# A change to a kernel

A Trainium2 kernel in raw Bass. Each change is traced through the code before it is run; then its result is given, and at the end why.

## The inputs

From the reference program:

~~~python
kernel_name = 'mk_adaln_d2_jaxref_r8_d8c63c'
~~~

The reference program's inputs, by name, type and shape:

~~~text
L0_attn_x: float32 [16, 256, 128]
L0_attn_Wattn: float32 [128, 384]
L0_attn_battn: float32 [384]
L0_attn_Wproj: float32 [128, 128]
L0_attn_bproj: float32 [128]
L0_attn_embk: float32 [128, 8]
L0_attn_embv: float32 [128, 8]
L0_ffn_gate_w: float32 [128, 8]
L0_ffn_c_fc: float32 [8, 128, 512]
L0_ffn_fc_bias: float32 [8, 1, 512]
L0_ffn_c_proj: float32 [8, 512, 128]
L0_ffn_proj_bias: float32 [8, 1, 128]
L0_c: float32 [16, 128]
L0_wmod: float32 [128, 768]
L1_attn_wq: float32 [128, 128]
L1_attn_bq: float32 [128]
L1_attn_wk: float32 [128, 128]
L1_attn_bk: float32 [128]
L1_attn_wv: float32 [128, 128]
L1_attn_bv: float32 [128]
L1_attn_wo: float32 [128, 128]
L1_attn_bo: float32 [128]
L1_attn_wi1: float32 [64, 128]
L1_attn_bi1: float32 [64]
L1_attn_wi2: float32 [1, 64]
L1_attn_bi2: float32 [1]
L1_ffn_Wr: float32 [128, 8]
L1_ffn_br: float32 [8]
L1_ffn_Wi: float32 [8, 128, 512]
L1_ffn_bi: float32 [8, 512]
L1_ffn_Wg: float32 [8, 128, 512]
L1_ffn_bg: float32 [8, 512]
L1_ffn_Wo: float32 [8, 512, 128]
L1_ffn_bo: float32 [8, 128]
L1_ffn_gamma: float32 [8, 128]
L1_ffn_beta: float32 [8, 128]
L1_c: float32 [16, 128]
L1_wmod: float32 [128, 768]
~~~

## The kernel

This version passes the check below. Parts that the changes do not touch are left out, as marked.

~~~python
from contextlib import ExitStack
import concourse.bass as bass
from concourse import mybir
ALU = mybir.AluOpType
ACT = mybir.ActivationFunctionType
AX = mybir.AxisListType
F32 = mybir.dt.float32
I32 = mybir.dt.int32
U32 = mybir.dt.uint32
BF16 = mybir.dt.bfloat16
P = 128
B, T, C, H = 16, 256, 128, 16
HD = C // H
NTOK = B * T
NT = NTOK // P
# ... lines 16 to 25 left out
E = 8
def view(ap, offset, dims):
    return bass.AP(ap.tensor, ap.offset + offset, [list(ap.ap[0])] + dims)
def wait(eng, sem, value):
    if isinstance(value, int) and value <= 0:
        return
    eng.wait_ge(sem, value)
def phase_semaphore(nc, k, name):
    sem = nc.alloc_semaphore(name)
# ... lines 35 to 41 left out
class Chain:
    def __init__(self, eng, sem):
        self.eng, self.sem, self.n = eng, sem, 0
    def __call__(self, ins):
        self.n += 1
        ins.then_inc(self.sem, 1)
        self.eng.wait_ge(self.sem, self.n)
def norm_phase(nc, k, name, layer, which, beside, r=None):
    shift_i, scale_i = 3 * which, 3 * which + 1
    with ExitStack() as ctx:
        def sb(n, s, dt=F32):
            return ctx.enter_context(nc.sbuf_tensor(n + name, s, dt))
        def sem(n):
            return phase_semaphore(nc, k, n + name)
# ... lines 56 to 68 left out
        block = ctx.enter_context(nc.Block())
# ... lines 70 to 138 left out
        def _(act):
            for n in range(NCH + (3 if r else 2)):
# ... lines 141 to 144 left out
                if 1 <= n <= NCH and n % 2 == 0:
# ... lines 146 to 148 left out
                    for j in range(4):
                        t = 4 * c + j
                        m = act.activation(normed[:, c % 3, j * P:(j + 1) * P], ps_in[:, c % 3, j * P:(j + 1) * P], ACT.Identity,
                                           scale=rstd[:, t:t + 1], bias=shift[:, t:t + 1])
                    m.then_inc(norm_act, 1)
                if 2 <= n < NCH + 2:
                    c = n - 2
                    act.wait_ge(back, c + 1)
                    for s in range(CH // T):
                        b = c * (CH // T) + s
                        m = act.activation(k.hT[:, b * T:(b + 1) * T], ps_out[:, c % 2, s * T:(s + 1) * T], ACT.Identity,
                                           scale=k.mod[:, layer, scale_i, b:b + 1], bias=k.mod[:, layer, shift_i, b:b + 1])
# ... lines 161 to 175 left out
def spread(sp, a, b, paced=None):
    for z in range(2):
        for t in range(TB):
            if paced and t % 4 == 0:
                sp.wait_ge(paced, NP * (b - 2) + 2 * z + t // 4 + 1)
            at = 64 * z + HD * t
# ... lines 182 to 193 left out
def open_phase(nc, d, k, a):
    with ExitStack() as ctx:
        def sb(n, s, dt=F32):
            return ctx.enter_context(nc.sbuf_tensor(n, s, dt))
        def sem(n):
            return phase_semaphore(nc, k, n)
# ... lines 200 to 220 left out
        pool_step, dve_step = sem("pool_step0"), sem("dve_step0")
        exp_ready, silu_ready, cond_turned, cond_copied, mod_ready, mod_done = (
            sem(n) for n in ("exp_ready", "silu_ready", "cond_turned", "cond_copied", "mod_ready", "mod_done"))
# ... lines 224 to 229 left out
        block = ctx.enter_context(nc.Block())
# ... lines 231 to 392 left out
        def _(act):
            def modulate(n):
# ... lines 395 to 397 left out
                for s in range(CH // T):
                    b = n * (CH // T) + s
                    m = act.activation(k.hT[:, b * T:(b + 1) * T], ps_h[:, n % 2, s * T:(s + 1) * T], ACT.Identity,
                                       scale=k.mod[:, 0, 1, b:b + 1], bias=k.mod[:, 0, 0, b:b + 1])
# ... lines 402 to 405 left out
            for i in range(NCH + 3):
                if i < NCH:
                    act.wait_ge(var_ready, i + 1)
                    act.activation(std[:, 4 * i:4 * i + 4], moments[:, 4 * i:4 * i + 4, 1], ACT.Sqrt,
                                   bias=k.eps[:, 0:1]).then_inc(std_ready, 1)
                if 1 <= i <= EARLY:
# ... lines 412 to 414 left out
                    for j in range(4):
                        t = 4 * n + j
                        m = act.activation(normed[:, n % 2, j * P:(j + 1) * P], x_rows[:, t, :], ACT.Identity,
                                           scale=rstd[:, t:t + 1], bias=shift[:, t:t + 1])
# ... lines 419 to 500 left out
def rel_attention_phase(nc, k, a):
    with ExitStack() as ctx:
        def sb(n, s, dt=F32):
            return ctx.enter_context(nc.sbuf_tensor(n, s, dt))
        def sem(n):
            return phase_semaphore(nc, k, n)
# ... lines 507 to 525 left out
        block = ctx.enter_context(nc.Block())
# ... lines 527 to 530 left out
        def place(m):
# ... lines 532 to 558 left out
        def _(sp):
            for b in range(2, B):
                if b % 2 == 0:
                    sp.wait_ge(a.q_out[b // 2], 16)
                sp.wait_ge(a.rel_ready, b - 1)
                spread(sp, a, b, score)
# ... lines 565 to 612 left out
        def _(pe):
            def scores(m):
# ... lines 615 to 628 left out
                for s in range(2):
                    for hp in range(2):
                        for i in range(4):
                            for z in range(2):
                                tile = 4 * (2 * j + s) + i
                                near = slice(max(0, TB * tile - NREL), TB * (tile + 1))
                                at = T + TB * z - TB * tile
# ... lines 636 to 772 left out
        def _(act):
# ... lines 774 to 777 left out
            def copy(m):
                j, t = m % NP, turns(m)
                for unit in units(m):
                    act.wait_ge(turned, t + 1)
                    for row, to, n, ch, s in unit:
                        act.activation(probT[to:to + n, store(m, ch), :, (2 * j + s) % 4, :],
                                       ps_t[row:row + n, t % 2, :].rearrange("p (g c) -> p g c", g=GROUPS),
                                       ACT.Copy).then_inc(copied, 1)
                    t += 1
            def copy_rel(m):
                act.wait_ge(rel_done, m + 1)
                wait(act, rel_masked, m - 2)
                act.activation(rel_raw[:, m % 3, :], ps_r[:, 0:T], ACT.Copy).then_inc(rel_copied, 1)
            def gate(b):
                act.wait_ge(projd, b + 1)
                wait(act, added, b - 1)
                act.activation(upd[:, b % 2, :], ps_y[:, 0, :], ACT.Identity, scale=k.mod[:, 0, 2, b:b + 1],
                               bias=a.gate_bias[:, b:b + 1]).then_inc(gated, 1)
# ... lines 796 to 806 left out
KEPT = max(1, int(T * 0.3))
def sparse_loads(sp, d, a):
    def column(name, n):
# ... lines 810 to 813 left out
    sp.dma_start(a.bq[:, :], column("L1_attn_bq", P), allow_slow_non_contiguous=True).then_inc(a.w_in, 16)
    sp.dma_start(a.bo[:, :], column("L1_attn_bo", P), allow_slow_non_contiguous=True).then_inc(a.w_in, 16)
    sp.dma_start(a.bi1[:, :], column("L1_attn_bi1", C // 2), allow_slow_non_contiguous=True).then_inc(a.w_in, 16)
# ... lines 817 to 824 left out
def middle_phase(nc, k, r, a):
    with ExitStack() as ctx:
        def sb(n, s, dt=F32):
            return ctx.enter_context(nc.sbuf_tensor(n, s, dt))
        def sem(n):
            return phase_semaphore(nc, k, n)
# ... lines 831 to 833 left out
        before = sb("before", [P, 2, T])
        got, rows_in = r.got, r.rows_in
        part = sb("part", [P, 3, 4, C])
        both = sb("both", [P, 2, 4, C])
# ... lines 838 to 853 left out
        part_ready, both_ready, combined, added = sem("part_ready"), sem("both_ready"), sem("combined"), sem("added0")
# ... lines 855 to 857 left out
        w_turned, w_copied, wi2_ready, pool_step = sem("w_turned1"), sem("w_copied1"), sem("wi2_ready"), sem("pool_step_m")
        q_ready, kv_ready, hid_ready, imp_ready = sem("q_ready1"), sem("kv_ready1"), sem("hid_ready1"), sem("imp_ready1")
        q_copied, kv_copied, hid_copied, imp_copied = sem("q_copied1"), sem("kv_copied1"), sem("hid_copied1"), sem("imp_copied1")
        col_turned, col_ready, ranked, bq_ready = sem("col_turned"), sem("col_ready"), sem("ranked"), sem("bq_ready")
        block = ctx.enter_context(nc.Block())
# ... lines 863 to 866 left out
        def _(sp):
            for n in range(LEAD, NCH):
                choice_rows(sp, k, r, n)
        @block.gpsimd
        def _(pool):
            step = Chain(pool, pool_step)
            step(pool.memset(before[:, :, :], -TINY))
            step(pool.affine_select(out=before[:, :, :], in_=before[:, :, :], compare_op=ALU.is_gt, fill=0.0, base=0,
                                    pattern=[[P, 2], [-1, T]], channel_multiplier=1))
            step(pool.memset(a.head_mask[:, :], 1.0))
            for p in range(4):
                m = a.head_mask[4 * HD * p:4 * HD * (p + 1), :]
                step(pool.affine_select(out=m, in_=m, compare_op=ALU.is_ge, fill=0.0, base=0,
                                        pattern=[[-HD, 4]], channel_multiplier=1))
                step(pool.affine_select(out=m, in_=m, compare_op=ALU.is_ge, fill=0.0, base=HD - 1,
                                        pattern=[[HD, 4]], channel_multiplier=-1))
            pool.iota(a.places[:, :], [[1, KEPT]], base=0, channel_multiplier=0,
                      allow_small_or_imprecise_dtypes=True).then_inc(const_ready, 1)
        @block.tensor
        def _(pe):
# ... lines 887 to 930 left out
            pe.transpose(ps_kv[:, 0:C // 2], a.wi1_rows[:, :], k.ident[0:C // 2, 0:C // 2]).then_inc(w_turned, 1)
# ... lines 932 to 952 left out
        def _(act):
            def weigh(n):
                act.wait_ge(rows_in[n], 16 * TOPK)
                wait(act, both_ready, 4 * (n - 2))
                for j in range(4):
                    t = 4 * n + j
                    act.activation(part[:, n % 3, j, :], got[:, 0, t, :], ACT.Copy, scale=r.weight[:, t:t + 1]).then_inc(part_ready, 1)
            def deviation(n):
                act.wait_ge(var_ready, n + 1)
                act.activation(std[:, 4 * n:4 * n + 4], moments[:, 4 * n:4 * n + 4, 1], ACT.Sqrt,
                               bias=k.eps[:, 0:1]).then_inc(std_ready, 1)
            def normalize(n):
                act.wait_ge(shift_ready, n + 1)
                wait(act, back, n - 1)
                for j in range(4):
                    t = 4 * n + j
                    m = act.activation(normed[:, n % 2, j * P:(j + 1) * P], ps_in[:, n % 2, j * P:(j + 1) * P], ACT.Identity,
                                       scale=rstd[:, t:t + 1], bias=shift[:, t:t + 1])
                m.then_inc(norm_done, 1)
            def modulate(n):
                act.wait_ge(back, n + 1)
                wait(act, kv_ready, 2 * (n - 1))
                for s in range(CH // T):
                    b = n * (CH // T) + s
                    m = act.activation(hT[:, n % 2, s * T:(s + 1) * T], ps_out[:, s * T:(s + 1) * T], ACT.Identity,
                                       scale=k.mod[:, 1, 1, b:b + 1], bias=k.mod[:, 1, 0, b:b + 1])
                m.then_inc(h_ready, 1)
            def rectify(n):
                act.wait_ge(hid_ready, n + 1)
                wait(act, imp_ready, n - 1)
                act.activation(hid[:, n % 2, :], ps_i[0:C // 2, :], ACT.Relu, bias=a.bi1[:, 0:1]).then_inc(hid_copied, 1)
            def queries(n):
                act.wait_ge(q_ready, n + 1)
                act.activation(a.qT[:, n * CH:(n + 1) * CH], ps_q[:, :], ACT.Identity, scale=QK_SCALE,
                               bias=a.bq[:, 0:1]).then_inc(q_copied, 1)
            def importance(n):
                act.wait_ge(imp_ready, n + 1)
                act.activation(imp_row[:, n * CH:(n + 1) * CH], ps_i[:, :], ACT.Identity, bias=a.bi2[:, 0:1]).then_inc(imp_copied, 1)
            act.wait_ge(w_turned, 1)
            act.activation(w_T[:, :], ps_q[:, 0:3 * C], ACT.Copy).then_inc(w_copied, 1)
            act.activation(a.wo_T[:, :], ps_q[:, 3 * C:4 * C], ACT.Copy).then_inc(w_copied, 1)
            act.activation(wi1_T[:, :], ps_kv[:, 0:C // 2], ACT.Copy).then_inc(w_copied, 1)
# ... lines 995 to 1011 left out
        def _(dve):
# ... lines 1013 to 1030 left out
            def weigh(n):
                wait(dve, combined, n - 1)
                for j in range(4):
                    t = 4 * n + j
                    dve.wait_ge(part_ready, t + 1)
                    dve.scalar_tensor_tensor(out=both[:, n % 2, j, :], in0=got[:, 1, t, :], scalar=r.weight[:, NT + t:NT + t + 1],
                                             in1=part[:, n % 3, j, :], op0=ALU.mult, op1=ALU.add).then_inc(both_ready, 1)
            def invert(n):
                c = slice(4 * n, 4 * n + 4)
                dve.wait_ge(std_ready, n + 1)
                dve.reciprocal(rstd[:, c], std[:, c]).then_inc(rstd_ready, 1)
# ... lines 1042 to 1049 left out
            def rank(n):
# ... lines 1051 to 1055 left out
                wait(dve, ranked, n)
# ... lines 1057 to 1062 left out
                m.then_inc(ranked, 1)
            dve.tensor_scalar(wi2_rep[:, :], k.ones[0:C // 2, :], a.wi2[:, 0:1], None, ALU.mult).then_inc(wi2_ready, 1)
# ... lines 1065 to 1087 left out
def flat_pieces():
    pieces = []
    for h in range(4):
        r = 0
        while r < KEPT:
            c, at = divmod(KEPT * h + r, P)
# ... lines 1094 to 1097 left out
def sparse_attention_phase(nc, k, a):
    with ExitStack() as ctx:
        def sb(n, s, dt=F32):
            return ctx.enter_context(nc.sbuf_tensor(n, s, dt))
        def sem(n):
            return phase_semaphore(nc, k, n)
# ... lines 1104 to 1126 left out
        block = ctx.enter_context(nc.Block())
# ... lines 1128 to 1134 left out
        def _(sp):
            sp.wait_ge(values_clear, 1)
            for b in range(B):
                sp.wait_ge(v_ready, b + 1)
                wait(sp, gated, b - 2)
                for h, r, n, c, at in pieces:
                    sp.dma_start(view(v_flat[at:at + n, b % 3, c, :, :], HD * h, [[4 * HD, 4], [1, HD]]),
                                 view(v_rows[r:r + n, b % 2, :], HD * h, [[4 * HD, 4], [1, HD]])).then_inc(v_in[b % 2], 16)
# ... lines 1143 to 1207 left out
        def _(dve):
            def shift(m):
                s = view(ps_s[:, 0, :], 0, [[CH, 4], [KEPT, 4], [1, KEPT]])
                dve.wait_ge(score, m + 1)
                dve.tensor_reduce(neg_max[:, m % 2, :, :], s, AX.X, ALU.max, negate=True).then_inc(maxed, 1)
# ... lines 1213 to 1216 left out
            def row_sums(m):
                dve.wait_ge(expd, m + 1)
                dve.tensor_reduce(row_sum[:, m // 2 % 2, m % 2, :], prob[:, m % 2, :, :, :].rearrange("p g h r -> p (g h) r"),
                                  AX.X, ALU.add).then_inc(summed, 1)
            def invert(b):
                dve.wait_ge(summed, 2 * (b + 1))
                dve.reciprocal(row_inv[:, b % 2, :, :], row_sum[:, b % 2, :, :]).then_inc(inv_ready, 1)
# ... lines 1224 to 1237 left out
        def _(act):
            def split_values(b):
# ... lines 1240 to 1242 left out
                act.activation(k_rows[:, b % 2, :], ps_g[:, k_at:k_at + KEPT], ACT.Copy).then_inc(k_copied, 1)
                if b >= 2:
                    act.wait_ge(v_in[b % 2], 16 * len(pieces) * (b // 2))
                act.activation(v_rows[:, b % 2, :], ps_g[0:KEPT, v_at:v_at + C], ACT.Copy).then_inc(v_ready, 1)
# ... lines 1247 to 1250 left out
            def copy(m):
                b, u = m // 2, m % 2
                for c in range(CHUNKS):
                    t, n = CHUNKS * m + c, flat_rows(c)
                    act.wait_ge(turned, t + 1)
                    act.activation(probT[0:n, b % 2, c, :, u * P:(u + 1) * P],
                                   ps_t[0:n, t % 2, :].rearrange("p (g q) -> p g q", g=4), ACT.Copy).then_inc(copied, 1)
            def copy_inv(b):
                act.wait_ge(y_done, b + 1)
                act.activation(inv_y[:, :], ps_y[:, 1, :], ACT.Copy).then_inc(inv_copied, 1)
            def gate(b):
                act.wait_ge(projd, b + 1)
                wait(act, added, b - 1)
                act.activation(upd[:, b % 2, :], ps_y[:, 0, :], ACT.Identity, scale=k.mod[:, 1, 2, b:b + 1],
                               bias=a.gate_bias[:, b:b + 1]).then_inc(gated, 1)
# ... lines 1266 to 1315 left out
TOPK = 2
FF = 4 * C
FK = FF // P
# ... lines 1319 to 1321 left out
SC = NTOK * TOPK // P + E - 1
PAIR_TILES = (SC - E) // 2
XTILES = PAIR_TILES + SC - 2 * PAIR_TILES
# ... lines 1325 to 1328 left out
KT = TOPK * NT
def route_tables(nc, k, r, name, gate_w, gate_b, weights):
    r.w_in, r.const_ready, pool_step = (phase_semaphore(nc, k, n + name) for n in ("w_in", "const_ready", "pool_step"))
    r.rows_act, r.rows_dve, r.h_stored = (phase_semaphore(nc, k, n + name) for n in ("rows_act", "rows_dve", "h_stored"))
    r.tables_in = phase_semaphore(nc, k, "tables_in" + name)
    r.loads = 16 if gate_b is None else 32
    def beside(block):
        @block.sync
        def _(sp):
            sp.dma_start(r.w[:, :], gate_w).then_inc(r.w_in, 16)
            if gate_b is not None:
                sp.dma_start(r.bias[:, :], bass.AP(gate_b.tensor, 0, [[0, P], [1, E]])).then_inc(r.w_in, 16)
            for f, (_, b) in enumerate(weights.fc):
                for g in range(FK):
                    sp.dma_start(r.fc_biases[:, :, f, g], b[:, g * P:(g + 1) * P].rearrange("e p -> p e"),
                                 allow_slow_non_contiguous=True).then_inc(r.tables_in, 16)
            for i, t in enumerate(weights.rows):
                sp.dma_start(r.out_rows[:, i, :, :], bass.AP(t.tensor, 0, [[0, P], [1, E * C]])).then_inc(r.tables_in, 16)
            for n in range(NCH):
                sp.wait_ge(r.rows_act, n + 1)
                sp.wait_ge(r.rows_dve, n + 1)
                sp.dma_start(k.h_dram.rearrange("(n p) c -> p n c", p=P)[:, 4 * n:4 * n + 4, :],
                             r.rows[:, 4 * n:4 * n + 4, 0:C]).then_inc(r.h_stored, 16)
        @block.gpsimd
        def _(pool):
            step = Chain(pool, pool_step)
            def count(out, pattern, base=0, channel_multiplier=0):
                step(pool.iota(out, pattern, base=base, channel_multiplier=channel_multiplier,
                               allow_small_or_imprecise_dtypes=True))
            step(pool.memset(r.later[:, :], 0.0))
            step(pool.affine_select(out=r.later[:, :], in_=r.later[:, :], compare_op=ALU.is_gt, fill=-1.0, base=0,
                                    pattern=[[1, P]], channel_multiplier=-1))
            count(r.prio[:, :], [[-1, E]], base=E)
# ... lines 1362 to 1374 stand in the diff
            return ctx.enter_context(nc.sbuf_tensor(n + name, s, dt))
        def sem(n):
            return phase_semaphore(nc, k, n + name)
        logit = r.rows[:, :, C:C + E]
        hit = sb("hit", [P, TOPK, NT, E])
        eq = sb("eq", [P, NT, E])
        top = sb("top", [P, TOPK, NT])
        best = sb("best", [P, NT])
        gap = sb("gap", [P, NT])
# ... lines 1384 to 1390 stand in the diff
        past, past_odd = sb("past", [P, E]), sb("past_odd", [P, E])
        bound, top_half = sb("bound", [P, E]), sb("top_half", [P, 1])
        start, last = sb("start", [P, E]), sb("last", [P, E])
        late = sb("late", [P, KT, E])
        past_all = sb("past_all", [P, XTILES])
        more = sb("more", [P, E, MAXH])
# ... lines 1397 to 1417 stand in the diff
            sp.wait_ge(r.h_stored, 16 * NCH)
        @block.tensor
        def _(pe):
            pe.wait_ge(r.const_ready, 1)
            pe.wait_ge(hit_ready, 1)
            h = hit[:, :, :, :].rearrange("p c t e -> p (c t e)")
            pe.matmul(ps[:, 0, :], later[:, :], h, start=True, stop=False)
            pe.wait_ge(upto_ready, 1)
# ... lines 1426 to 1450 stand in the diff
            def over_e(v, n=NT):
                return view(v, 0, [[1, n], [0, E]])
            def for_all(v, n=NT):
                return view(v, 0, [[0, n], [1, E]])
            dve.wait_ge(r.rows_act, NCH)
            dve.wait_ge(r.const_ready, 1)
            dve.wait_ge(r.w_in, r.loads)
            if biased:
                step(dve.tensor_tensor(logit[:, :, :], logit[:, :, :], for_all(bias[:, :]), ALU.add))
            for c in range(TOPK):
                step(dve.tensor_reduce(top[:, c, :], logit[:, :, :], AX.X, ALU.max))
                step(dve.tensor_tensor(eq[:, :, :], logit[:, :, :], over_e(top[:, c, :]), ALU.is_equal))
                step(dve.tensor_tensor(eq[:, :, :], eq[:, :, :], for_all(prio[:, :]), ALU.mult))
                step(dve.tensor_reduce(best[:, :], eq[:, :, :], AX.X, ALU.max))
                step(dve.tensor_tensor(hit[:, c, :, :], eq[:, :, :], over_e(best[:, :]), ALU.is_equal))
                if c == 0:
                    step(dve.scalar_tensor_tensor(out=logit[:, :, :], in0=hit[:, 0, :, :], scalar=NEG, in1=logit[:, :, :],
                                                  op0=ALU.mult, op1=ALU.add))
            dve.tensor_tensor(gap[:, :], top[:, 1, :], top[:, 0, :], ALU.subtract).then_inc(gap_ready, 1)
            dve.sem_inc(hit_ready, 1)
            hits = hit[:, :, :, :].rearrange("p c t e -> p (c t) e")
            for e in range(E):
                m = dve.tensor_tensor_scan(view(upto[:, :, :], e, [[E, KT]]), k.ones[:, 0:KT],
# ... lines 1474 to 1479 stand in the diff
            step(dve.tensor_copy(pairs_i[:, :], need[:, :]))
            step(dve.tensor_scalar(odd_i[:, :], pairs_i[:, :], 1, None, ALU.bitwise_and))
            step(dve.tensor_copy(odd[:, :], odd_i[:, :]))
            step(dve.tensor_tensor(pairs[:, :], need[:, :], odd[:, :], ALU.subtract))
            step(dve.tensor_tensor_scan(past[:, :], k.ones[:, 0:E], pairs[:, :], 0.0, ALU.mult, ALU.add))
# ... lines 1485 to 1490 stand in the diff
            step(dve.tensor_tensor(last[:, :], past_odd[:, :], odd[:, :], ALU.subtract))
# ... lines 1492 to 1500 stand in the diff
            step(dve.tensor_tensor(rank[:, :, :], rank[:, :, :], late[:, :, :], ALU.add))
            step(dve.tensor_tensor(ranked[:, :, :], rank[:, :, :], hits, ALU.mult))
            step(dve.tensor_reduce(slot[:, :], ranked[:, :, :], AX.X, ALU.add))
            step(dve.tensor_copy(slot_i[:, :], slot[:, :]))
# ... lines 1505 to 1535 stand in the diff
            step(dve.tensor_scalar(r.token[:, :], token_f[:, :], 0.0, None, ALU.max))
            step(dve.scalar_tensor_tensor(out=free[:, :], in0=owner[:, :], scalar=0.0, in1=slot_id[:, :],
                                          op0=ALU.is_equal, op1=ALU.mult))
            step(dve.scalar_tensor_tensor(out=r.dest[:, :], in0=owner[:, :], scalar=-1.0, in1=free[:, :],
                                          op0=ALU.add, op1=ALU.add))
UNROLL = 4
LEAD = 2
def choice_rows(sp, k, r, n):
    for c in range(TOPK):
        first = c * NT + 4 * n
        sp.dma_start(r.got[:, c, 4 * n:4 * n + 4, :],
                     k.y_dram.rearrange("(n p) c -> p n c", p=P)[:, first:first + 4, :]).then_inc(r.rows_in[n], 16)
def expert_phase(nc, k, r, name, weights, gated, ahead):
# ... lines 1549 to 1551 left out
    with ExitStack() as ctx:
        def sb(n, s, dt=F32):
            return ctx.enter_context(nc.sbuf_tensor(n + name, s, dt))
        def sem(n):
            return phase_semaphore(nc, k, n + name)
# ... lines 1557 to 1583 left out
        block = ctx.enter_context(nc.Block())
        def exists(j):
            return 0 <= j < XTILES
        def count(j):
            return j // UNROLL + 1
        def moved(j):
            return sum(halves(i) for i in range(j % UNROLL, j + 1, UNROLL)) if j >= 0 else 0
        @block.sync
        def _(sp):
            if gated:
                sp.wait_ge(halved, 1)
            else:
                sp.wait_ge(tables_in, 16 * (nf * FK + nr))
            for j in range(XTILES):
                s = j % UNROLL
                wait(sp, out_ready, j - UNROLL + 1)
                e = sp.value_load(r.expert[0:1, j:j + 1], min_val=0, max_val=E - 1)
                for f, (w, _) in enumerate(weights.fc):
                    sp.dma_start(fc[:, s, f, :], w[bass.ds(e, 1), :, :].rearrange("o p f -> (o p) f")).then_inc(w_in[s], 16)
                sp.dma_start(proj[:, s, :, :], weights.proj[bass.ds(e, 1), :, :].rearrange("o (f p) c -> p (o f) c", p=P)).then_inc(w_in[s], 16)
                sp.dma_start(fc_bias[:, s, :], fc_biases[:, bass.ds(e, 1), :, :]).then_inc(w_in[s], 16)
            if ahead:
                ahead(sp)
            for i in range(UNROLL):
                sp.wait_ge(stored[i], 16 * moved(XTILES - 1 - (XTILES - 1 - i) % UNROLL))
            for n in range(LEAD):
                choice_rows(sp, k, r, n)
        @block.tensor
        def _(pe):
            def first_layer(n):
                slot, w = n % UNROLL, P * halves(n)
                pe.wait_ge(w_in[slot], 16 * nw * count(n))
# ... lines 1616 to 1647 left out
        def _(act):
            for n in range(-1, XTILES + 1):
                if exists(n):
                    slot, w = n % UNROLL, P * halves(n)
                    for g in range(2):
                        for l in range(nf):
                            act.wait_ge(fc_ready, 2 * nf * n + g * nf + l + 1)
                            wait(act, out_ready, n - 1)
                            out = (act1, act2)[l]
                            for f in (2 * g, 2 * g + 1):
                                m = act.activation(out[:, slot % 2, f, 0:w], ps_h[:, l, g, f % 2, 0:w],
                                                   ACT.Tanh if l else ACT.Gelu, scale=0.5 if l else 1.0,
                                                   bias=fc_bias[:, slot, l * FK + f:l * FK + f + 1])
                            m.then_inc(act_ready, 1)
                n = n + 1
                if exists(n):
                    act.wait_ge(x_turned, n + 1)
                    wait(act, fc_ready, 2 * nf * (n - 1))
                    act.activation(x_T[:, n % 2, 0:P * halves(n)], ps_x[:, 0:P * halves(n)], ACT.Copy).then_inc(x_copied, 1)
# ... lines 1667 to 1771 left out
def final_phase(nc, d, k, r):
    with ExitStack() as ctx:
        def sb(n, s, dt=F32):
            return ctx.enter_context(nc.sbuf_tensor(n, s, dt))
        def sem(n):
            return phase_semaphore(nc, k, n)
        got, rows_in = r.got, r.rows_in
        part = sb("part_f", [P, 3, 4, C])
        both = sb("both_f", [P, 2, 4, C])
# ... lines 1781 to 1783 left out
        part_ready, both_ready, combined, added = sem("part_ready_f"), sem("both_ready_f"), sem("combined_f"), sem("added_f")
        turned, copied, stored = sem("turned_f"), sem("copied_f"), sem("stored_f")
        block = ctx.enter_context(nc.Block())
# ... lines 1787 to 1789 left out
        def _(pe):
            def combine(n):
                pe.wait_ge(both_ready, 4 * (n + 1))
                wait(pe, added, n - 1)
                for j in range(4):
                    m = pe.transpose(ps_c[:, n % 2, j * P:(j + 1) * P], both[:, n % 2, j, :], k.ident[:, :])
                m.then_inc(combined, 1)
            def to_rows(n):
                pe.wait_ge(added, n + 1)
                wait(pe, copied, n - 1)
                for j in range(4):
                    t = 4 * n + j
                    m = pe.transpose(ps_r[:, n % 2, j * P:(j + 1) * P], k.xT[:, t * P:(t + 1) * P], k.ident[:, :])
                m.then_inc(turned, 1)
            for i in range(NCH + 1):
                if chunk(i):
                    combine(i)
                if chunk(i - 1):
                    to_rows(i - 1)
        @block.scalar
        def _(act):
            def weigh(n):
                act.wait_ge(rows_in[n], 16 * TOPK)
                wait(act, both_ready, 4 * (n - 2))
                for j in range(4):
                    t = 4 * n + j
                    act.activation(part[:, n % 3, j, :], got[:, 0, t, :], ACT.Copy, scale=r.weight[:, t:t + 1]).then_inc(part_ready, 1)
            for i in range(NCH + 2):
                if chunk(i):
                    weigh(i)
                if chunk(i - 2):
                    act.wait_ge(turned, i - 1)
                    act.activation(rows[:, i - 2, :], ps_r[:, i % 2, :], ACT.Copy).then_inc(copied, 1)
        @block.vector
        def _(dve):
            def weigh(n):
                wait(dve, combined, n - 1)
                for j in range(4):
                    t = 4 * n + j
                    dve.wait_ge(part_ready, t + 1)
                    dve.scalar_tensor_tensor(out=both[:, n % 2, j, :], in0=got[:, 1, t, :], scalar=r.weight[:, NT + t:NT + t + 1],
# ... lines 1831 to 1845 left out
        def _(sp):
            for n in range(LEAD, NCH):
                choice_rows(sp, k, r, n)
            out = d["out"].rearrange("(n p) c -> p n c", p=P)
            for n in range(NCH):
                sp.wait_ge(copied, n + 1)
                sp.dma_start(out[:, 4 * n:4 * n + 4, :], rows[:, n, :].rearrange("p (j c) -> p j c", j=4)).then_inc(stored, 16)
            sp.wait_ge(stored, 16 * NCH)
def experts(nc, d, k, name, layer, gate_w, gate_b, capacity, weights, gated, ahead, then):
    with ExitStack() as ctx:
        def sb(n, s, dt=F32):
            return ctx.enter_context(nc.sbuf_tensor(n + name, s, dt))
        r = Place()
        r.weight, r.expert = sb("weight", [P, KT]), sb("expert", [P, XTILES], I32)
# ... lines 1860 to 1872 stand in the diff
            route_phase(nc, k, r, name, gate_b is not None, capacity)
        r.got = sb("got", [P, TOPK, NT, C])
        r.rows_in = [phase_semaphore(nc, k, f"rows_in{n}_" + name) for n in range(NCH)]
        expert_phase(nc, k, r, "_x" + name, weights, gated, ahead)
        then(r)
def layer0_experts(nc, d, k, ahead, then):
    w = Place()
    w.fc = [(d["L0_ffn_c_fc"], d["L0_ffn_fc_bias"].rearrange("e o f -> (e o) f"))]
    w.proj = d["L0_ffn_c_proj"]
    w.rows = [d["L0_ffn_proj_bias"]]
    experts(nc, d, k, "_m0", 0, d["L0_ffn_gate_w"], None, CAPACITY, w, False, ahead, then)
def layers_between(nc, d, k):
    with ExitStack() as ctx:
        def sb(n, s, dt=F32):
            return ctx.enter_context(nc.sbuf_tensor(n, s, dt))
        a = Place()
        a.qT, a.kv = sb("qT1", [P, NTOK]), sb("kv1", [P, NT, 2 * C])
        a.wo_T, a.bo, a.gate_bias = sb("wo_T", [P, C]), sb("bo1", [P, 1]), sb("gate_bias1", [P, B])
        a.rank, a.places = sb("rank", [P, NT]), sb("places", [P, KEPT])
        a.head_mask = sb("head_mask1", [P, 4])
        with ExitStack() as early:
            def tb(n, s):
                return early.enter_context(nc.sbuf_tensor(n, s, F32))
            a.w_rows = tb("w_rows1", [P, 4, C])
            a.wi1_rows, a.wi2, a.bi2 = tb("wi1_rows", [C // 2, C]), tb("wi2", [C // 2, 1]), tb("bi2", [P, 1])
            a.bq, a.bi1, a.bkv = tb("bq1", [P, 1]), tb("bi1", [C // 2, 1]), tb("bkv1", [P, 2 * C])
            clear_semaphores(nc, k)
            a.w_in = phase_semaphore(nc, k, "w_in1")
# ... lines 1901 to 1917 left out
def build(nc, d):
    with ExitStack() as ctx:
        def sb(n, s, dt=F32):
            return ctx.enter_context(nc.sbuf_tensor(n, s, dt))
        k = Place()
        k.semaphores = []
        k.ident, k.ones, k.eps = sb("ident", [P, P]), sb("ones", [P, P]), sb("eps", [P, 1])
# ... lines 1925 to 1927 left out
        k.y_dram = nc.dram_tensor("y_dram", (TOPK * NTOK + SC * P, C), F32, kind="Internal").ap()
# ... lines 1929 to 1931 left out
def layer0_attention(nc, d, k):
    with ExitStack() as ctx:
        def sb(n, s, dt=F32):
            return ctx.enter_context(nc.sbuf_tensor(n, s, dt))
# ... lines 1936 to 1955 left out
        with ExitStack() as early:
            def tb(n, s):
                return early.enter_context(nc.sbuf_tensor(n, s, F32))
# ... lines 1959 to 1984 left out
~~~

## The check

Each version is built for the chip and then run in the instruction-level simulator with its race detector on. The run must end, and the outputs must be finite and agree with the reference within bounds. A version can fail by a data race, a semaphore race, a deadlock, NaN or inf, wrong values, a read of memory that it has not written, or a refusal by the build. The simulator fills memory that was never written with NaN and refuses most reads of bytes that still belong to an earlier tile.

## Change 1, to the kernel above

~~~diff
--- before.py
+++ after.py
@@ -1362,13 +1362,15 @@
             count(r.steps[:, :, :], [[0, E], [P, MAXH]])
             count(r.lane[:, :], [[1, P]])
             count(r.column[:, :], [[1, SC]])
-            count(r.choice_id[:, :], [[P, KT]], base=1, channel_multiplier=1)
+            count(r.choice[:, :], [[1, KT]])
+            count(r.token_part[:, :], [[0, 1]], base=1, channel_multiplier=1)
             count(r.slot_id[:, :], [[P, SC]], base=TOPK * NTOK + 1, channel_multiplier=1)
             count(r.tile_no[:, 0:PAIR_TILES, :], [[2, PAIR_TILES], [0, E]])
             count(r.tile_no[:, PAIR_TILES:XTILES, :], [[1, XTILES - PAIR_TILES], [0, E]], base=2 * PAIR_TILES)
             pool.sem_inc(r.const_ready, 1)
     return beside
 GROUP = 8
+ACT_LANES = (2, 5)
 def route_phase(nc, k, r, name, biased, capacity):
     with ExitStack() as ctx:
         def sb(n, s, dt=F32):
@@ -1384,7 +1386,7 @@
         upto = sb("upto", [P, KT, E])
         rank = sb("rank_e", [P, KT, E])
         ranked = sb("ranked_e", [P, KT, E])
-        keep = sb("keep", [P, KT])
+        keep, rank_rows = sb("keep", [P, KT]), sb("rank_rows", [P, KT, E])
         need = sb("need", [P, E])
         pairs_i, odd_i = sb("pairs_i", [P, E], I32), sb("odd_i", [P, E], I32)
         pairs, odd = sb("pairs", [P, E]), sb("odd", [P, E])
@@ -1397,21 +1399,25 @@
         slot = sb("slot_f", [P, KT])
         tile_e = sb("tile_e", [P, XTILES])
         slot_i, part_i = sb("slot_i", [P, KT], I32), sb("part_i", [P, 2, KT], I32)
-        part_f = sb("part_f", [P, 2, KT])
-        lane_hit = sb("lane_hit", [P, 2, GROUP, P])
-        column_eq = sb("column_eq", [P, 2, GROUP, SC])
-        column_hit = sb("column_hit", [P, 2 * GROUP, SC])
-        owner_T = sb("owner_T", [SC, P])
+        reached = sb("reached", [P, XTILES, E])
+        neg_part, lane_off = sb("neg_part", [P, KT]), sb("lane_off", [P, GROUP, P])
+        part_f = sb("part_f", [P, 2, KT], BF16)
+        lane_hit = sb("lane_hit", [P, 4, GROUP, P], BF16)
+        column_eq = sb("column_eq", [P, 2, GROUP, SC], BF16)
+        column_hit = sb("column_hit", [P, 2, GROUP, 2, SC], BF16)
         owner = sb("owner", [P, SC])
         token_f, second, free = sb("token_f", [P, SC]), sb("second", [P, SC]), sb("free", [P, SC])
         ps = ctx.enter_context(nc.psum_tensor("ps_route" + name, [P, 3, CH], F32))
         bias, prio, later, steps, tile_no = r.bias, r.prio, r.later, r.steps, r.tile_no
-        lane, column, choice_id, slot_id = r.lane, r.column, r.choice_id, r.slot_id
+        lane, column, choice, slot_id = r.lane, r.column, r.choice, r.slot_id
         dve_step = sem("dve_step")
         gap_ready, exp_ready, hit_ready, upto_ready = sem("gap_ready"), sem("exp_ready"), sem("hit_ready"), sem("upto_ready")
         total_ready, rank_ready = sem("total_ready"), sem("rank_ready")
-        lane_ready, eq_ready, column_ready, placed = sem("lane_ready"), sem("eq_ready"), sem("column_ready"), sem("placed")
-        owner_copied, owner_turned = sem("owner_copied"), sem("owner_turned")
+        lane_dve, lane_act, eq_ready, placed = sem("lane_dve"), sem("lane_act"), sem("eq_ready"), sem("placed")
+        token_column, choice_column = sem("token_column"), sem("choice_column")
+        neg_ready, lane_off_ready = sem("neg_ready"), sem("lane_off_ready")
+        past_ready, part_ready, place_copied, weight_ready, pool_step = (
+            sem(n) for n in ("past_ready", "part_ready", "place_copied", "weight_ready", "pool_step_r"))
         block = ctx.enter_context(nc.Block())
         @block.sync
         def _(sp):
@@ -1426,25 +1432,80 @@
             pe.matmul(ps[:, 1, 0:E], k.ones[:, :], upto[:, KT - 1, :], start=True, stop=True).then_inc(total_ready, 1)
             pe.matmul(ps[:, 0, :], k.ones[:, :], upto[:, :, :].rearrange("p n e -> p (n e)"), start=False, stop=True).then_inc(rank_ready, 1)
             for n in range(KT):
+                g = n // GROUP
                 if n % GROUP == 0:
-                    pe.wait_ge(lane_ready, n // GROUP + 1)
-                pe.wait_ge(column_ready, n + 1)
-                pe.matmul(ps[0:SC, 2, 0:P], column_hit[:, n % (2 * GROUP), :], lane_hit[:, n // GROUP % 2, n % GROUP, :],
-                          start=n == 0, stop=n == KT - 1).then_inc(placed, 1)
-            pe.wait_ge(owner_copied, 1)
-            pe.transpose(ps[:, 0, 0:SC], owner_T[:, :], k.ident[0:SC, 0:SC]).then_inc(owner_turned, 1)
+                    if g in ACT_LANES:
+                        pe.wait_ge(lane_act, ACT_LANES.index(g) + 1)
+                    else:
+                        pe.wait_ge(lane_dve, g + 1 - sum(p < g for p in ACT_LANES))
+                    pe.wait_ge(token_column, g + 1)
+                    pe.wait_ge(choice_column, g + 1)
+                x = pe.matmul(ps[:, 2, 0:2 * SC], lane_hit[:, g % 4, n % GROUP, :],
+                              column_hit[:, g % 2, n % GROUP, :, :].rearrange("p a c -> p (a c)"), start=n == 0, stop=n == KT - 1)
+                if n % GROUP == GROUP - 1:
+                    x.then_inc(placed, 1)
+        @block.gpsimd
+        def _(pool):
+            step = Chain(pool, pool_step)
+            def choices(g):
+                pool.wait_ge(eq_ready, g + 1)
+                wait(pool, placed, g - 1)
+                pool.tensor_tensor(column_hit[:, g % 2, :, 1, :], column_eq[:, g % 2, :, :],
+                                   view(choice[:, :], GROUP * g, [[1, GROUP], [0, SC]]), ALU.mult).then_inc(choice_column, 1)
+            at = tile_no[:, :, :]
+            pool.wait_ge(past_ready, 1)
+            step(pool.tensor_scalar(past_all[:, :], view(at, 0, [[E, XTILES]]), top_half[:, 0:1], -float(E), ALU.is_ge, ALU.mult))
+            step(pool.tensor_tensor(reached[:, :, :], at, view(past[:, :], 0, [[0, XTILES], [1, E]]), ALU.subtract))
+            step(pool.tensor_scalar(reached[:, :, :], reached[:, :, :], 0.0, None, ALU.is_ge))
+            step(pool.tensor_tensor(at, at, view(past_odd[:, :], 0, [[0, XTILES], [1, E]]), ALU.subtract))
+            step(pool.tensor_scalar(at, at, 0.0, None, ALU.is_ge))
+            step(pool.tensor_tensor(at, at, reached[:, :, :], ALU.add))
+            w = E // 2
+            while w:
+                step(pool.tensor_tensor(view(at, 0, [[E, XTILES], [1, w]]), view(at, 0, [[E, XTILES], [1, w]]),
+                                        view(at, w, [[E, XTILES], [1, w]]), ALU.add))
+                w //= 2
+            step(pool.tensor_tensor(tile_e[:, :], view(at, 0, [[E, XTILES]]), past_all[:, :], ALU.add))
+            step(pool.tensor_scalar(r.expert[:, :], tile_e[:, :], float(E - 1), None, ALU.min))
+            pool.wait_ge(part_ready, 1)
+            for g in range(KT // GROUP):
+                choices(g)
+            if capacity is not None:
+                pool.wait_ge(place_copied, 1)
+                hits = hit[:, :, :, :].rearrange("p c t e -> p (c t) e")
+                step(pool.tensor_tensor(rank_rows[:, :, :], rank_rows[:, :, :], hits, ALU.mult))
+                w = E // 2
+                while w:
+                    step(pool.tensor_tensor(rank_rows[:, :, 0:w], rank_rows[:, :, 0:w], rank_rows[:, :, w:2 * w], ALU.add))
+                    w //= 2
+                step(pool.tensor_scalar(keep[:, :], view(rank_rows[:, 0, :], 0, [[E, KT]]), float(capacity), None, ALU.is_lt))
+                pool.wait_ge(weight_ready, 1)
+                step(pool.tensor_tensor(r.weight[:, :], r.weight[:, :], keep[:, :], ALU.mult))
         @block.scalar
         def _(act):
             act.wait_ge(gap_ready, 1)
             act.activation(gap[:, :], gap[:, :], ACT.Exp).then_inc(exp_ready, 1)
-            for n in range(KT):
-                if n % GROUP == 0:
-                    act.wait_ge(eq_ready, n // GROUP + 1)
-                wait(act, placed, n - 2 * GROUP + 1)
-                act.activation(column_hit[:, n % (2 * GROUP), :], column_eq[:, n // GROUP % 2, n % GROUP, :], ACT.Copy,
-                               scale=choice_id[:, n:n + 1]).then_inc(column_ready, 1)
-            act.wait_ge(placed, KT)
-            act.activation(owner_T[:, :], ps[0:SC, 2, 0:P], ACT.Copy).then_inc(owner_copied, 1)
+            if capacity is not None:
+                act.wait_ge(rank_ready, 1)
+                act.activation(rank_rows[:, :, :].rearrange("p n e -> p (n e)"), ps[:, 0, :], ACT.Copy).then_inc(place_copied, 1)
+            def lanes(g):
+                if g == ACT_LANES[0]:
+                    act.wait_ge(neg_ready, 1)
+                for i in range(GROUP):
+                    x = act.activation(lane_off[:, i, :], lane[:, :], ACT.Square, bias=neg_part[:, GROUP * g + i:GROUP * g + i + 1])
+                x.then_inc(lane_off_ready, 1)
+                act.wait_ge(lane_off_ready, ACT_LANES.index(g) + 1)
+                wait(act, placed, g - 3)
+                act.activation(lane_hit[:, g % 4, :, :], lane_off[:, :, :], ACT.Relu, scale=-1.0, bias=k.ones[:, 0:1]).then_inc(lane_act, 1)
+            for g in range(KT // GROUP):
+                act.wait_ge(eq_ready, g + 1)
+                wait(act, placed, g - 1)
+                act.activation(column_hit[:, g % 2, :, 0, :], column_eq[:, g % 2, :, :], ACT.Copy,
+                               scale=r.token_part[:, 0:1]).then_inc(token_column, 1)
+                if g == 0:
+                    lanes(ACT_LANES[0])
+                elif g + 1 == ACT_LANES[1] - 1:
+                    lanes(ACT_LANES[1])
         @block.vector
         def _(dve):
             step = Chain(dve, dve_step)
@@ -1474,6 +1535,11 @@
                                            view(hits, e, [[E, KT]]), 0.0, ALU.mult, ALU.add)
             m.then_inc(upto_ready, 1)
             place = ps[:, 0, :].rearrange("p (n e) -> p n e", e=E)
+            dve.wait_ge(exp_ready, 1)
+            step(dve.tensor_scalar(best[:, :], gap[:, :], 1.0, None, ALU.add))
+            step(dve.reciprocal(r.weight[:, 0:NT], best[:, :]))
+            step(dve.tensor_tensor(r.weight[:, NT:KT], r.weight[:, 0:NT], gap[:, :], ALU.mult))
+            dve.sem_inc(weight_ready, 1)
             dve.wait_ge(total_ready, 1)
             step(dve.tensor_tensor(more[:, :, :], view(ps[:, 1, 0:E], 0, [[1, E], [0, MAXH]]), steps[:, :, :], ALU.is_gt))
             step(dve.tensor_reduce(need[:, :], more[:, :, :], AX.X, ALU.add))
@@ -1485,6 +1551,7 @@
             step(dve.tensor_tensor_scan(past_odd[:, :], k.ones[:, 0:E], odd[:, :], 0.0, ALU.mult, ALU.add))
             step(dve.tensor_scalar(top_half[:, :], past[:, E - 1:E], float(2 * PAIR_TILES), None, ALU.max))
             step(dve.tensor_scalar(past_odd[:, :], past_odd[:, :], top_half[:, 0:1], None, ALU.add))
+            dve.sem_inc(past_ready, 1)
             step(dve.tensor_scalar(bound[:, :], pairs[:, :], float(P), None, ALU.mult))
             step(dve.tensor_tensor(start[:, :], past[:, :], pairs[:, :], ALU.subtract))
             step(dve.tensor_scalar(start[:, :], start[:, :], float(P), None, ALU.mult))
@@ -1492,9 +1559,6 @@
             step(dve.tensor_tensor(last[:, :], last[:, :], past[:, :], ALU.subtract))
             step(dve.tensor_scalar(last[:, :], last[:, :], float(P), None, ALU.mult))
             dve.wait_ge(rank_ready, 1)
-            if capacity is not None:
-                step(dve.tensor_tensor(ranked[:, :, :], place, hits, ALU.mult))
-                step(dve.tensor_reduce(keep[:, :], ranked[:, :, :], AX.X, ALU.add))
             step(dve.tensor_tensor(late[:, :, :], place, for_all(bound[:, :], KT), ALU.is_ge))
             step(dve.tensor_tensor(late[:, :, :], late[:, :, :], for_all(last[:, :], KT), ALU.mult))
             step(dve.tensor_tensor(rank[:, :, :], place, for_all(start[:, :], KT), ALU.add))
@@ -1505,31 +1569,21 @@
             step(dve.tensor_scalar(part_i[:, 0, :], slot_i[:, :], P.bit_length() - 1, None, ALU.logical_shift_right))
             step(dve.tensor_scalar(part_i[:, 1, :], slot_i[:, :], P - 1, None, ALU.bitwise_and))
             step(dve.tensor_copy(part_f[:, :, :], part_i[:, :, :]))
+            dve.sem_inc(part_ready, 1)
+            dve.tensor_scalar(neg_part[:, :], part_i[:, 1, :], -1.0, None, ALU.mult).then_inc(neg_ready, 1)
             for g in range(KT // GROUP):
-                wait(dve, column_ready, GROUP * (g - 1))
+                wait(dve, token_column, g - 1)
+                wait(dve, choice_column, g - 1)
                 dve.tensor_tensor(column_eq[:, g % 2, :, :], view(column[:, :], 0, [[0, GROUP], [1, SC]]),
                                   view(part_f[:, 0, :], GROUP * g, [[1, GROUP], [0, SC]]), ALU.is_equal).then_inc(eq_ready, 1)
-                wait(dve, placed, GROUP * (g - 1))
-                dve.tensor_tensor(lane_hit[:, g % 2, :, :], view(lane[:, :], 0, [[0, GROUP], [1, P]]),
-                                  view(part_f[:, 1, :], GROUP * g, [[1, GROUP], [0, P]]), ALU.is_equal).then_inc(lane_ready, 1)
-            at = tile_no[:, :, :]
-            reached = view(late[:, 0, :], 0, [[E, XTILES], [1, E]])
-            step(dve.tensor_scalar(past_all[:, :], view(at, 0, [[E, XTILES]]), top_half[:, 0:1], -float(E), ALU.is_ge, ALU.mult))
-            step(dve.tensor_tensor(reached, at, for_all(past[:, :], XTILES), ALU.is_ge))
-            step(dve.tensor_tensor(at, at, for_all(past_odd[:, :], XTILES), ALU.is_ge))
-            step(dve.tensor_tensor(at, at, reached, ALU.add))
-            step(dve.tensor_reduce(tile_e[:, :], at, AX.X, ALU.add))
-            step(dve.tensor_tensor(tile_e[:, :], tile_e[:, :], past_all[:, :], ALU.add))
-            step(dve.tensor_scalar(r.expert[:, :], tile_e[:, :], float(E - 1), None, ALU.min))
-            dve.wait_ge(exp_ready, 1)
-            step(dve.tensor_scalar(best[:, :], gap[:, :], 1.0, None, ALU.add))
-            step(dve.reciprocal(r.weight[:, 0:NT], best[:, :]))
-            step(dve.tensor_tensor(r.weight[:, NT:KT], r.weight[:, 0:NT], gap[:, :], ALU.mult))
-            if capacity is not None:
-                step(dve.scalar_tensor_tensor(out=r.weight[:, :], in0=keep[:, :], scalar=float(capacity), in1=r.weight[:, :],
-                                              op0=ALU.is_lt, op1=ALU.mult))
-            dve.wait_ge(owner_turned, 1)
-            step(dve.tensor_copy(owner[:, :], ps[:, 0, 0:SC]))
+                if g not in ACT_LANES:
+                    wait(dve, placed, g - 3)
+                    dve.tensor_tensor(lane_hit[:, g % 4, :, :], view(lane[:, :], 0, [[0, GROUP], [1, P]]),
+                                      view(part_f[:, 1, :], GROUP * g, [[1, GROUP], [0, P]]), ALU.is_equal).then_inc(lane_dve, 1)
+            dve.wait_ge(placed, KT // GROUP)
+            step(dve.tensor_copy(second[:, :], ps[:, 2, 0:SC]))
+            step(dve.scalar_tensor_tensor(out=owner[:, :], in0=ps[:, 2, SC:2 * SC], scalar=float(P), in1=second[:, :],
+                                          op0=ALU.mult, op1=ALU.add))
             step(dve.tensor_scalar(second[:, :], owner[:, :], float(NTOK), float(-NTOK), ALU.is_gt, ALU.mult))
             step(dve.scalar_tensor_tensor(out=token_f[:, :], in0=owner[:, :], scalar=-1.0, in1=second[:, :],
                                           op0=ALU.add, op1=ALU.add))
@@ -1860,13 +1914,13 @@
         r.token, r.dest = sb("token", [P, SC], I32), sb("dest", [P, SC], I32)
         r.fc_biases, r.out_rows = sb("fc_biases", [P, E, len(weights.fc), FK]), sb("out_rows", [P, len(weights.rows), E, C])
         with ExitStack() as early:
-            def tb(n, s):
-                return early.enter_context(nc.sbuf_tensor(n + name, s, F32))
+            def tb(n, s, dt=F32):
+                return early.enter_context(nc.sbuf_tensor(n + name, s, dt))
             k.hT = tb("hT", [P, NTOK])
             r.w, r.bias, r.prio, r.later = tb("gate_w", [P, E]), tb("gate_b", [P, E]), tb("prio", [P, E]), tb("earlier", [P, P])
             r.steps, r.tile_no = tb("steps", [P, E, MAXH]), tb("tile_no", [P, XTILES, E])
-            r.lane, r.column = tb("lane", [P, P]), tb("column", [P, SC])
-            r.choice_id = tb("choice_id", [P, KT])
+            r.lane, r.column = tb("lane", [P, P], BF16), tb("column", [P, SC], BF16)
+            r.choice, r.token_part = tb("choice", [P, KT], BF16), tb("token_part", [P, 1])
             r.slot_id = tb("slot_id", [P, SC])
             r.rows = tb("h_rows", [P, NT, C + E])
             norm_phase(nc, k, "_n" + name, layer, 1, route_tables(nc, k, r, name, gate_w, gate_b, weights), r)
~~~

### Trace

1. The diff, hunk by hunk.
- Tables: `choice_id` is replaced by `r.choice` [P,KT] and `r.token_part` [P,1]; `ACT_LANES = (2, 5)`.
- `rank_rows` is new.
- New `reached`, `neg_part`, `lane_off`. `part_f`, `lane_hit` (4 slots), `column_eq` and `column_hit` [P,2,GROUP,2,SC] become BF16; ten or more new semaphores.
- PE: operands swapped, output `ps[:, 2, 0:2*SC]`, `placed` once per group, transpose removed.
- New Pool block: expert table, `choices`, capacity mask.
- ACT: copy of `ps[:, 0, :]` to `rank_rows`, `lanes`, one copy per group.
- DVE: weights moved up, `weight_ready`, `past_ready`, `part_ready`, `neg_ready`; capacity lines removed; `owner` read from bank 2.
- `lane`, `column`, `choice` allocated BF16.

2. Constants. NT = 32, KT = 64, E = 8, 8 groups. SC = 4096·2/128 + 7 = 71, PAIR_TILES = 31, XTILES = 31 + 71 − 62 = 40. The output `ps[:, 0, :]` takes h of 2·32·8 = 512 columns, so CH = 512 and `ps[:, i, :]` is one 2 KiB bank each. The new matmul writes 142 fp32 columns, inside bank 2.

3. Is the owner value kept? Old id: `[[P, KT]], base=1, channel_multiplier=1` gives 128n + p + 1. New: half 0 holds eq·(p+1), half 1 holds eq·n, and `owner = ps[SC:2SC]·128 + ps[0:SC]` gives 128n + p + 1. An empty slot gives 0 + 0. The output partition is now the lane, which is what the removed transpose produced. Values: p+1 ≤ 128, n ≤ 63, lane ≤ 127, column ≤ 70, all exact in bf16. `lanes`: Relu(1 − (lane − part)²) is 1 on a match and 0 for any integer distance ≥ 1. The arithmetic holds.

4. Counts on the placement loop.
- PE `lane_dve` targets: g=0→1, 1→2, 3→3, 4→4, 6→5, 7→6. DVE increments at g = 0,1,3,4,6,7, six in all. They match.
- `lane_act`: g=2→1, g=5→2. ACT runs `lanes(2)` after g=0 and `lanes(5)` when g+1 = 4, after g=3.
- `lanes(2)`: slot 2, `placed ≥ −1` skipped. `lanes(5)`: slot 1, last read by group 1, `wait(act, placed, 2)` covers it; groups 0 and 1 need from ACT `token_column` 1 and 2, already issued.
- DVE g=4 slot 0 waits `placed ≥ 1`; g=6 slot 2 waits 3; g=7 slot 3 waits 4. Each is the earlier reader's count.
- `column_eq` slot g%2: g=2 waits `token_column ≥ 1` and `choice_column ≥ 1`; g=7 waits 6. Both readers of group g−2 are done.
- `column_hit` slot g%2: ACT and Pool wait `placed ≥ g−1`, the end of group g−2, and write different halves.
- `neg_ready` rises before DVE's loop, so ACT's wait in `lanes(2)` holds no cycle. `placed` ends at 8 = KT//GROUP.
No cycle and no mismatched count turns up.

5. `lane_off` reuse. `lanes(5)` overwrites what the Relu of `lanes(2)` read. Before it ACT waits `placed ≥ 2` at g=3, which covers groups 0 and 1 only, not group 2. The `eq_ready ≥ 4` wait follows DVE's `token_column ≥ 2`; that increment sits on the g=1 copy, which ACT issued after the Relu. The order rests on ACT's FIFO queue plus that round trip, and is probably accepted.

6. Pool operands. `hit`, `rank_rows`, `tile_no`, `past`, `past_odd`, `top_half` are all SBUF. `past_ready` follows chained steps writing `past`, `past_odd`, `top_half`; the printed later DVE lines only read them. Subtract then `is_ge 0` equals the old compare; the halving loop w = 4, 2, 1 sums 8 columns. Whether GpSimd accepts an fp32-to-int32 `tensor_scalar` into `r.expert`, or mixed broadcast bf16 inputs, the Trainium skill does not say. `r.weight`: Pool waits `weight_ready` and DVE does not touch it again in the printed lines of `route_phase`.

7. The new read of bank 0. ACT does `act.wait_ge(rank_ready, 1)` and then `act.activation(rank_rows..., ps[:, 0, :], ACT.Copy).then_inc(place_copied, 1)`, all 128 partitions and 512 columns. It is emitted when `capacity is not None`; layer 0 passes `CAPACITY`, whose definition is left out, but `float(capacity)` is used as a number. DVE has `place = ps[:, 0, :]`, does `dve.wait_ge(rank_ready, 1)` and then reads `place` twice: `late = place is_ge bound` and `rank = place + start`. Both engines are released by the same increment of the same matmul.

8. Does anything order these two readers?
- `place_copied` is incremented by ACT and waited on in one place only, `pool.wait_ge(place_copied, 1)`.
- DVE's waits before its first `place` read: `exp_ready` (the Exp precedes the copy on ACT, so it says nothing of the copy), `total_ready`, `rank_ready`, and its own `dve_step`.
- DVE's first wait on ACT after that is `token_column ≥ 1` at g=2, long after both reads.
- ACT's waits before the copy: `gap_ready` and `rank_ready`. Through PE, `rank_ready` follows `upto_ready`, which is before DVE's reads.
Neither direction has an edge. In the old code ACT read only bank 2, after `placed ≥ KT`, and bank 0 had DVE as its single reader.

9. Is read against read a fault? The Trainium skill, "PSUM — Partial Sum Buffer", states that two engines on the same bank and quadrant at once raise a collision error, a ScalarE read with a VectorE read included, and that colliding readers mostly get wrong data. Here both cover all four quadrants of bank 0. On timing, DVE has about twenty chained steps after `total_ready` and may often arrive after the copy, yet no semaphore makes it so; the pair is unordered on every schedule. This is a PSUM bank conflict in layer 0's `route_phase`.

10. The other banks. Bank 1: PE writes, DVE reads after `total_ready`. Bank 2: PE writes groups 0 to 7, DVE reads after `placed ≥ 8`; ACT no longer touches it. `start=n == 0` clears bits in bank 2 only. The removed transpose into bank 0 takes `owner_copied` and `owner_turned` with it, and nothing printed still waits on them.

11. Build. The semaphore count grows by about eight per route phase; the allocator's lines are left out, so no total can be formed. SBUF: `lane_hit` stays 8192 bytes, `lane_off` adds 4096, `rank_rows` 2048, `reached` 1280, `column_eq` halves; growth is small. bf16 matmul inputs into fp32 PSUM are legal; the builder's low-precision check on bf16 outputs is not visible.

12. Weighing. Values and counts close. A build refusal over a Pool operand or bf16 output is possible but no printed line shows it. The unordered ScalarE and VectorE reads of `ps[:, 0, :]` after `rank_ready` are shown by the printed lines and are met early, before the placement loop. The forecast is a race report for a PSUM bank conflict on bank 0; a pass would need the detector to let two reads of one bank go.

Verdict before the run: it fails with a data race (chance of passing: 22 in 100).

### Result

The version failed with a data race.

~~~text
PsumBankConflict: PSUM bank conflict (core 0): DVE READ(ps_route_m0) and the earlier Activation READ(ps_route_m0) both use PSUM bank 0, partitions 0-31, and nothing orders them: the earlier instruction is Activation instruction #456 and engine DVE is only synchronized with Activation instructions through #455.
Prior Instruction I-10516 : ACT Activation wait:S[rank_ready_m0]>=1 out=[dt.float32@rank_rows_m0_set:[[512, 128], [1, 512]]] in=[dt.float32@ps_route_m0_set:[[1536, 128], [1, 512]], 0, 1, 0] func=ActivationFunctionType.Copy  update:S[place_copied_m0]++1
Current Instruction I-10641 : DVE TensorTensor wait:S[rank_ready_m0]>=1 out=[dt.float32@late_m0_set:[[512, 128], [1, 512]]] in=[dt.float32@ps_route_m0_set:[[1536, 128], [1, 512]], dt.float32@bound_m0_set:[[8, 128], [0, 64], [1, 8]]] op=AluOpType.is_ge  update:S[dve_step_m0]++1
~~~

## Trying a fix

Steps 7 to 9 found this. The message's Activation instruction #456 is the `rank_rows` copy, and its DVE TensorTensor is the `late` read of bank 0. DVE, synchronized only through #455, needs a wait on `place_copied` before that read.

~~~diff
--- before.py
+++ after.py
@@ -1560,4 +1560,6 @@
             step(dve.tensor_scalar(last[:, :], last[:, :], float(P), None, ALU.mult))
             dve.wait_ge(rank_ready, 1)
+            if capacity is not None:
+                dve.wait_ge(place_copied, 1)
             step(dve.tensor_tensor(late[:, :, :], place, for_all(bound[:, :], KT), ALU.is_ge))
             step(dve.tensor_tensor(late[:, :, :], late[:, :, :], for_all(last[:, :], KT), ALU.mult))
~~~

The copy increments `place_copied` once on completion, so both DVE reads of `place` follow it. ACT needs only `gap_ready` and `rank_ready` beforehand, both independent of this DVE wait, so no cycle arises. The condition matches the copy's condition, and Pool's wait for 1 is unchanged. No space is added. The remaining risk is a later fault the first one hid: `lane_off` reuse, or Pool operand types. A pass is likelier. Chance of passing: 82 in 100.

The patched version passed the check.

The run confirms that waiting for `place_copied` closes the conflict; the patched version was not run on a chip. The patch cures the fault, since both VectorE reads of `place` now follow the copy's completion. Nothing of the change is undone, and no printed line shows a second place to mend.

## Why change 1 failed

The deciding rule is in the Trainium skill, "PSUM — Partial Sum Buffer": two engines on one bank and quadrant at once collide, ScalarE read with VectorE read included, and colliding readers mostly get wrong data. A chip would be harmed whenever the two reads overlap in time; that was not run.

Before the change ScalarE read only bank 2, so VectorE was the single reader of bank 0.

The trace in hindsight. Steps 7 to 9 decided it: step 8 showed no edge between the two readers of bank 0, and step 9 applied the read-against-read rule. Two counts are slightly off, neither bearing on the outcome. Eleven semaphore names are new and four are gone, so the route phase's own go from 13 to 20, a growth of 7, where step 11 says "about eight". Step 9's "about twenty chained steps" are sixteen between `total_ready` and `rank_ready`. Step 8's list of VectorE's waits is incomplete: it leaves out `r.rows_act`, `r.const_ready` and `r.w_in` at the head of the block. None of them waits for the copy, so the missing edge stands. The build accepted the Pool operands and bf16 outputs doubted in steps 6 and 11. The `lane_off` reuse of step 5, left there as "probably accepted", is untouched in the patched version, which passed. Step 7 rested on the left-out `CAPACITY`; the message from layer 0 bears it out.

To carry over. When a change gives a second engine an access to a PSUM bank, list the accesses of every engine to that bank in the same quadrants, and find a semaphore path between each two that come from different engines, reads included. Both readers waiting on the same producer's semaphore does not order them against each other.
